# Sync-engine streams written out as straight-line code in the placement, edge and results passes, with a shorter `settle` for constant counts

A Trainium2 kernel in raw Bass, reviewed for correctness before it was run.

## The reference

~~~python
import numpy as np
import jax
import jax.numpy as jnp
def _softmax(x, axis=-1):
    return jax.nn.softmax(x, axis=axis)
def _gelu(x):
    return jax.nn.gelu(x, approximate=True)
def _silu(x):
    return jax.nn.silu(x)
def _sigmoid(x):
    return jax.nn.sigmoid(x)
def _layernorm(x, axis=-1, eps=1e-05):
    m = jnp.mean(x, axis=axis, keepdims=True)
    v = jnp.var(x, axis=axis, keepdims=True)
    return (x - m) / jnp.sqrt(v + eps)
def _scatter_add(tgt, idx, src, axis=0):
    return tgt.at[idx].add(src)
def _segment_sum(src, seg, n):
    return jax.ops.segment_sum(src, seg, n)
kernel_name = 'mk_gnn_resnorm_d2_gnn_r64_12c019'
def setup_inputs(seed: int=0):
    np.random.seed(seed)
    _w = jnp.asarray
    def _rec_inputs():
        import jax
        import jax.numpy as jnp
        _gk = jax.random.key(seed)
        x = 7.22e-05 + 1 * jax.random.normal(jax.random.fold_in(_gk, 1), (100000, 64), jnp.float32)
        src = jax.random.randint(jax.random.fold_in(_gk, 2), (50000,), 0, 100000, jnp.int32)
        dst = jnp.minimum((100000 * jax.random.uniform(jax.random.fold_in(_gk, 3), (50000,)) ** 2.0).astype(jnp.int32), 99999)
        _o = jnp.argsort(dst, stable=True)
        src = src[_o]
        dst = dst[_o]
        return (x, src, dst)
    x, src, dst = _rec_inputs()
    def _L0_gnn_setup():
        import jax, jax.numpy as jnp
        import numpy as np
        N = 2048
        IN_DIM = 64
        OUT_DIM = 64
        K = 6
        E = N * K
        key = jax.random.key(seed)
        k1, k2, k3, k4 = jax.random.split(key, 4)
        x = jax.random.normal(k1, (N, IN_DIM), dtype=jnp.float32)
        W = jax.random.normal(k2, (2 * IN_DIM, OUT_DIM), dtype=jnp.float32) / np.sqrt(2 * IN_DIM)
        b = jax.random.normal(k3, (OUT_DIM,), dtype=jnp.float32) * 0.01
        tgt = jnp.repeat(jnp.arange(N, dtype=jnp.int32), K)
        src = jax.random.randint(k4, (E,), 0, N, dtype=jnp.int32)
        edge_index = jnp.stack([tgt, src], axis=0)
        return {'x': x, 'W': W, 'b': b, 'edge_index': edge_index}
    _L0_gnn_all = _L0_gnn_setup()
    _L0_gnn_in = {k: v for k, v in _L0_gnn_all.items() if k in ('W', 'b')}
    del _L0_gnn_all
    def _L1_gnn_setup():
        import jax, jax.numpy as jnp
        import numpy as np
        N_NODES = 100000
        N_EDGES = 25000
        N_CHANNELS = 64
        HIDDEN_DIM = 32
        POLY_DEGREE = 5
        DEG_CLAMP = 1000000.0
        key = jax.random.key(seed)
        k1, k2, k3, k4, k5, k6 = jax.random.split(key, 6)
        x = jax.random.normal(k1, (N_NODES, N_CHANNELS), dtype=jnp.float32)
        edge_index = jax.random.randint(k2, (2, N_EDGES), 0, N_NODES, dtype=jnp.int32)
        fan1 = N_CHANNELS + 4
        W1 = jax.random.uniform(k3, (HIDDEN_DIM, fan1), jnp.float32, -1.0, 1.0) / np.sqrt(fan1)
        b1 = jax.random.uniform(k4, (HIDDEN_DIM,), jnp.float32, -1.0, 1.0) / np.sqrt(fan1)
        W2 = jax.random.uniform(k5, (POLY_DEGREE + 1, HIDDEN_DIM), jnp.float32, -1.0, 1.0) / np.sqrt(HIDDEN_DIM)
        b2 = jax.random.uniform(k6, (POLY_DEGREE + 1,), jnp.float32, -1.0, 1.0) / np.sqrt(HIDDEN_DIM)
        return {'x': x, 'edge_index': edge_index, 'W1': W1, 'b1': b1, 'W2': W2, 'b2': b2}
    _L1_gnn_all = _L1_gnn_setup()
    _L1_gnn_in = {k: v for k, v in _L1_gnn_all.items() if k in ('W1', 'b1', 'W2', 'b2')}
    del _L1_gnn_all
    return {'x': x, 'src': src, 'dst': dst, 'L0_gnn_W': _L0_gnn_in['W'], 'L0_gnn_b': _L0_gnn_in['b'], 'L1_gnn_W1': _L1_gnn_in['W1'], 'L1_gnn_b1': _L1_gnn_in['b1'], 'L1_gnn_W2': _L1_gnn_in['W2'], 'L1_gnn_b2': _L1_gnn_in['b2']}
def reference(x, src, dst, L0_gnn_W, L0_gnn_b, L1_gnn_W1, L1_gnn_b1, L1_gnn_W2, L1_gnn_b2):
    import jax
    import jax.numpy as jnp
    def _L0_gnn_ref(x, W, b, edge_index):
        import jax, jax.numpy as jnp
        import numpy as np
        N = 2048
        IN_DIM = 64
        OUT_DIM = 64
        K = 6
        E = N * K
        tgt = edge_index[0]
        src = edge_index[1]
        x_i = x[tgt]
        x_j = x[src]
        edge_feat = jnp.concatenate([x_i, x_j - x_i], axis=1)
        h = jax.nn.relu(edge_feat @ W + b)
        out = jax.ops.segment_max(h, tgt, num_segments=x.shape[0], indices_are_sorted=True)
        return jnp.maximum(out, 0.0)
    def _L1_gnn_ref(x, edge_index, W1, b1, W2, b2):
        import jax, jax.numpy as jnp
        import numpy as np
        N_NODES = 100000
        N_EDGES = 25000
        N_CHANNELS = 64
        HIDDEN_DIM = 32
        POLY_DEGREE = 5
        DEG_CLAMP = 1000000.0
        N, C = x.shape
        E = edge_index.shape[1]
        row, col = (edge_index[0], edge_index[1])
        deg = jax.ops.segment_sum(jnp.ones((E,), x.dtype), col, num_segments=N)
        deg_inv_sqrt = jnp.minimum(deg ** (-0.5), DEG_CLAMP)
        deg_inv_sqrt = jnp.where(jnp.isinf(deg_inv_sqrt), 0.0, deg_inv_sqrt)
        norm = deg_inv_sqrt[row] * deg_inv_sqrt[col]
        x_mean = x.mean(axis=0)
        stats = jnp.stack([x.mean(), x.std(ddof=1), jnp.asarray(N, x.dtype), jnp.asarray(E, x.dtype)])
        coeff_in = jnp.concatenate([x_mean, stats])
        h = jax.nn.relu(W1 @ coeff_in + b1)
        coeffs = jax.nn.softmax(W2 @ h + b2)
        result = coeffs[0] * x
        tx = x
        for k in range(1, POLY_DEGREE + 1):
            tx = jax.ops.segment_sum(norm[:, None] * tx[col], row, num_segments=N)
            result = result + coeffs[k] * tx
        return result
    edge_index = jnp.stack([src, dst])
    x = _layernorm(x + _L0_gnn_ref(x, L0_gnn_W, L0_gnn_b, edge_index), axis=-1)
    x = _layernorm(x + _L1_gnn_ref(x, edge_index, L1_gnn_W1, L1_gnn_b1, L1_gnn_W2, L1_gnn_b2), axis=-1)
    return x
_drawn_inputs = setup_inputs
def setup_inputs(seed=0):
    import zlib
    import numpy as np
    out = dict(_drawn_inputs(seed))
    spreads = {}
    factors = {'L0_gnn_b': 8.0}
    for name, (base, spread) in spreads.items():
        noise = np.random.default_rng([zlib.crc32(name.encode()), seed]).standard_normal(out[name].shape)
        drawn = base * np.exp(spread * noise) if base else spread * noise
        out[name] = jnp.asarray(drawn.astype(out[name].dtype))
    for name, factor in factors.items():
        out[name] = (out[name] * factor).astype(out[name].dtype)
    return out
~~~

## The kernel before

This version passed the check below.

Parts that the change does not touch are left out, as marked.

~~~python
from contextlib import ExitStack, contextmanager
import concourse.bass as bass
from concourse import mybir
FP32, FP16, BF16 = mybir.dt.float32, mybir.dt.float16, mybir.dt.bfloat16
I32, U32, U8 = mybir.dt.int32, mybir.dt.uint32, mybir.dt.uint8
ALU = mybir.AluOpType
ACT = mybir.ActivationFunctionType
AX = mybir.AxisListType
ds = bass.ds
P = 128
N = 100000
C = 64
E = 50000
HID = 32
NCOEF = 6
EPS = 1e-5
NEG = -1e30
ROUND = 12582912.0
FAR = float(1 << 20)
NP = 125
NC = N // NP
NR = NC // 2
NROW = 2 * NP
BANK = 512
ET = 392
EB = ET // 4
QB = 50
GT = 4
GPOS = GT * P
NG = 100
NT = NG * GT
NPOS = NG * GPOS
assert E + 2 * GPOS <= NPOS
BLK = 4
ZERO_ROW = NPOS
REC = 408 * P
REC_W = 17
EXT = C + 2
EXTW = C + 5
D_COL = C + 1
KN = 8
KD = 10
NCH = NC // KD
NST = 2 * GT + KN
ROUNDS = 49
TAIL_W = (NPOS + P - ROUNDS * 1024) * 3 * C // P
SPLIT = (0, 112, NP)
EARLY_D = 138
D_GT = 3
LATE = 1
def bc(ap, n):
    return ap.unsqueeze(2).to_broadcast([ap.shape[0], ap.shape[1], n])
@contextmanager
def semaphores(nc):
    held = []
    def sem(name):
        held.append(nc.alloc_semaphore(name))
        return held[-1]
    yield sem
    nc.clear_and_free_semaphores(held)
    nc.all_engine_barrier()
class Names:
    pass
class Chain:
    def __init__(self, eng, sem):
        self.eng, self.sem, self.n = eng, sem, 0
    def __call__(self, instruction):
        instruction.then_inc(self.sem, 1)
        self.n += 1
        self.eng.wait_ge(self.sem, self.n)
def settle(eng, k, *values):
    for v in values:
        eng.lower_val(v)
    eng.wait_ge(k.begun, 1)
    return values
def node_dma(eng, sem, dst, src):
    for a, b in zip(SPLIT, SPLIT[1:]):
        eng.dma_start(dst(a, b), src(a, b)).then_inc(sem, 16)
def build(nc, x, src, dst, W0, b0, W1, b1, W2, b2, out):
    def dram(name, shape, dt):
        return nc.dram_tensor(name, shape, dt).ap()
    d = Names()
    d.x, d.src, d.dst, d.out = x, src, dst, out
    d.W0, d.b0, d.W1, d.b1, d.W2, d.b2 = W0, b0, W1, b1, W2, b2
    d.src_rows = dram("src_rows", [ET * P], FP32)
    d.hi_rows = dram("hi_rows", [ET * P], FP32)
    d.dst_hi_rows = dram("dst_hi_rows", [ET * P], FP32)
    d.rec = dram("rec", [REC, EXT], FP32)
    d.x_ext = dram("x_ext", [N + 1, EXTW], FP32)
    d.factor = dram("factor", [N, 1], FP32)
    d.tab = [dram("tab0", [NPOS + P, 2 * C], FP32), dram("tab1", [NPOS + P, 3 * C], FP32)]
    d.own = dram("own", [NPOS + P, 2 * C], FP32)
    with ExitStack() as keep:
        def sb(name, shape, dt=FP32):
            return keep.enter_context(nc.sbuf_tensor(name, shape, dt))
        k = Names()
# ... lines 97 to 102 left out
        k.begun, k.late_away = nc.alloc_semaphore("begun"), nc.alloc_semaphore("late_away")
        count_and_place(nc, d, k)
        with nc.sbuf_tensor("cont", [C, NPOS + 16], U8) as cont, ExitStack() as scope:
            def sb(name, shape, dt=FP32):
                return scope.enter_context(nc.sbuf_tensor(name, shape, dt))
# ... lines 108 to 111 left out
            with ExitStack() as mixed:
                def mb(name, shape):
                    return mixed.enter_context(nc.sbuf_tensor(f"c_{name}", shape, FP32))
                k.rn, k.dev, k.t = mb("rn", [NP, NC]), mb("dev", [NP, NC]), mb("t", [NP, NC])
                with ExitStack() as summed:
                    k.sums_ps = summed.enter_context(nc.psum_tensor("sums", [KN, BANK], FP32))
                    k.M2, k.total = (summed.enter_context(nc.sbuf_tensor(nm, [P, NG + 1, NST], FP32)) for nm in ("M2", "total"))
                    k.qs, k.qrow = (summed.enter_context(nc.sbuf_tensor(nm, [P, w], FP32)) for nm, w in (("c_q", 2), ("c_qrow", 1)))
# ... lines 120 to 125 left out
            with nc.sbuf_tensor("ahead", [P, ROUNDS * 4 * HT * C], FP32) as k.ahead:
                sum_pass(nc, d, k, "H1", 1, gather=d.tab[1], chunks=(56, NCH), late=ROUNDS - LATE)
                results(nc, d, k)
def count_and_place(nc, d, k):
    with ExitStack() as scope:
        def sb(name, shape, dt=FP32):
            return scope.enter_context(nc.sbuf_tensor(name, shape, dt))
# ... lines 133 to 148 left out
        def sb(name, shape, dt=FP32):
            return front.enter_context(nc.sbuf_tensor(name, shape, dt))
# ... lines 151 to 163 left out
        with (nc.sbuf_tensor("ids", [P, 2, BLK, P], I32) as ids,
              nc.sbuf_tensor("id_rows", [P, 2, BLK, P], FP32) as rows,
              nc.sbuf_tensor("hirow", [P, 2, BLK, P], FP32) as hirow,
              nc.sbuf_tensor("bit", [P, BLK * P], FP32) as bit, nc.sbuf_tensor("high", [P, BLK * P], FP32) as high,
              nc.psum_tensor("tr_ps", [P, 4, BANK], FP32) as tr_ps, nc.Block() as block):
# ... lines 169 to 272 left out
        with ExitStack() as inner:
            isb = lambda name, shape, dt=FP32: inner.enter_context(nc.sbuf_tensor(name, shape, dt))
# ... lines 275 to 281 left out
            cps = [inner.enter_context(nc.psum_tensor(f"cps{w}", [NP, 2, BANK], FP32)) for w in range(3)]
# ... lines 283 to 370 left out
        with ExitStack() as inner:
            isb = lambda name, shape, dt=FP32: inner.enter_context(nc.sbuf_tensor(name, shape, dt))
# ... lines 373 to 385 left out
            fps = [inner.enter_context(nc.psum_tensor(f"fps{s}", [P, 4, QB], FP32)) for s in range(2)]
            aps = inner.enter_context(nc.psum_tensor("aps", [NP, 2, BANK], FP32))
            block = inner.enter_context(nc.Block())
            LAST = EB // 2 - 1
            @block.vector
            def _(dve):
# ... lines 392 to 399 left out
                def classify(i, s, ahead):
# ... lines 401 to 415 left out
                    dve.wait_ge(shifted[s], i + 1)
                    dve.tensor_scalar(near[:, s], moved[:, s], 1.0 / 512, ROUND, ALU.add, ALU.add).then_inc(near_ready[s], 1)
                    if ahead:
                        hot_bytes(i + 1, s)
# ... lines 420 to 479 left out
            def _(sp):
                def load(i, s):
                    twice, = settle(sp, k, i * 2)
                    sp.wait_ge(dist_done[s], twice)
# ... lines 484 to 523 left out
        with ExitStack() as inner:
            isb = lambda name, shape, dt=FP32: inner.enter_context(nc.sbuf_tensor(name, shape, dt))
# ... lines 526 to 529 left out
            offps = inner.enter_context(nc.psum_tensor("offps", [NP, BANK], FP32))
            block = inner.enter_context(nc.Block())
            @block.vector
            def _(dve):
                link = Chain(dve, ych)
                hs, hd = both[:], cnt[:, 2]
                dve.tensor_scalar(k.D[:], hd, 1e-12, None, ALU.max).then_inc(pref_in, 1)
                dve.memset(onesc[:], 1.0)
                link(dve.tensor_scalar(inn[:], hd, 0.0, None, ALU.is_gt))
                link(dve.tensor_tensor(kind[:, 0], near, inn[:], ALU.mult))
                dve.tensor_tensor(kind[:, 1], inn[:], kind[:, 0], ALU.subtract)
                link(dve.tensor_tensor(kind[:, 2], near, kind[:, 0], ALU.subtract))
                for w in range(3):
                    link(dve.tensor_tensor(part1[:, w], hs, kind[:, w], ALU.mult))
# ... lines 544 to 588 left out
        with ExitStack() as inner:
            isb = lambda name, shape, dt=FP32: inner.enter_context(nc.sbuf_tensor(name, shape, dt))
# ... lines 591 to 604 left out
            tps = [inner.enter_context(nc.psum_tensor(f"tps{s}", [NP, 2, BANK], FP32)) for s in range(2)]
            gps = [inner.enter_context(nc.psum_tensor(f"gps{j}", [P, BANK], FP32)) for j in range(4)]
            block = inner.enter_context(nc.Block())
            LAST = EB // 2 - 1
            @block.sync
            def _(sp):
# ... lines 611 to 615 left out
                    node_dma(sp, wide_in[s], lambda a, b: wide[a:b, s, :, 0:C], lambda a, b: by_column[0][a:b, cols, :])
                def widened(i, s):
                    again, = settle(sp, k, i + 1)
                    sp.wait_ge(wide_ready[s], again)
                    cols = ds(i * (2 * KN) + s * KN, KN)
                    node_dma(sp, wide_stored[s], lambda a, b: by_column[1][a:b, cols, :], lambda a, b: wide[a:b, s])
                def rows(i, s):
                    before, twice = settle(sp, k, i, i * 2)
                    sp.wait_ge(rows_used[s], before)
                    sp.wait_ge(dist_done[s], twice)
                    for to, of in ((hibc, d.hi_rows), (srcbc, d.src_rows)):
                        sp.dma_start(to[:, s], of[ds(i * GPOS + s * (ET // 2 * P), GPOS)].partition_broadcast(P)
                                     ).then_inc(rows_in[s], 16)
                for s in range(2):
                    rows(0, s)
                sp.dma_start(d.factor.rearrange("(p c) f -> p (c f)", c=NC), k.D[:]).then_inc(factor_stored, 16)
                sp.wait_ge(wide_blank, 1)
                for s in range(2):
                    widen(0, s)
                rows(1, 0)
                widened(0, 0)
                rows(1, 1)
                widened(0, 1)
                widen(1, 0)
                with sp.Fori(1, LAST) as i:
                    rows(i + 1, 0)
                    widened(i, 0)
                    widen(i, 1)
                    rows(i + 1, 1)
                    widened(i, 1)
                    widen(i + 1, 0)
                widened(LAST, 0)
                widen(LAST, 1)
                widened(LAST, 1)
                widen(LAST + 1, 0)
                widened(LAST + 1, 0)
                widen(LAST + 1, 1)
                widened(LAST + 1, 1)
                for s in range(2):
                    sp.wait_ge(wide_stored[s], (EB // 2 + 1) * 32)
                sp.wait_ge(factor_stored, 16)
            @block.vector
            def _(dve):
                def ranks(i, s):
                    dve.wait_ge(rows_in[s], i * 32 + 32)
                    for j in range(4):
                        t, n = ds(i * 4 + s * (ET // 2) + j, 1), (j + 1) * P
                        last = dve.scalar_tensor_tensor(eq[:, j, 0:n], srcbc[:, s, 0:n], recs[:, t, 1],
                                                        mask[:, GPOS - n:GPOS], ALU.is_equal, ALU.mult,
# ... lines 665 to 684 left out
                def positions(i, s):
# ... lines 686 to 689 left out
                    dve.tensor_tensor(pos[:, s], at[:, s], base[:, s], ALU.add).then_inc(pos_ready[s], 1)
                def turn(i, s, first=False):
                    ranks(i + s, 1 - s)
                    if not first:
                        positions(i + s - 1, 1 - s)
                    hots(i + s, 1 - s)
# ... lines 696 to 703 left out
                hots(0, 0)
                turn(0, 0, first=True)
                turn(0, 1)
                with dve.Fori(1, LAST) as i:
                    for s in range(2):
                        turn(i, s)
# ... lines 710 to 714 left out
            def _(pe):
# ... lines 716 to 726 left out
                high_part(0, 1).then_inc(low_left[0], 1)
                with pe.Fori(0, EB // 2) as i:
                    for s in range(2):
                        pe.wait_ge(hiT_ready[s], i + 1)
# ... lines 731 to 749 left out
            def _(act):
# ... lines 751 to 782 left out
                low(0, 0)
                with act.Fori(0, LAST) as i:
                    for s in range(2):
                        high(1 - s, i + s)
# ... lines 787 to 798 left out
            def _(pool):
# ... lines 800 to 812 left out
                link(pool.tensor_scalar(span[:], span[:], ROUND, None, ALU.subtract))
                link(pool.tensor_scalar(plan[:, 0:1], span[:, 0:1], 1.0, 2.0, ALU.add, ALU.max))
                link(pool.tensor_scalar(plan[:, 7:8], span[:, 3:4], 1.0, None, ALU.max))
                link(pool.tensor_scalar(span[:, 1:2], span[:, 1:2], plan[:, 0:1], None, ALU.max))
                link(pool.tensor_scalar(span[:, 2:3], span[:, 2:3], span[:, 1:2], None, ALU.max))
                link(pool.tensor_tensor(plan[:, 5:6], span[:, 1:2], plan[:, 0:1], ALU.subtract))
                link(pool.tensor_tensor(plan[:, 2:3], span[:, 2:3], plan[:, 5:6], ALU.subtract))
                link(pool.tensor_scalar(plan[:, 1:4:2], plan[:, 0:3:2], 1.0, None, ALU.subtract))
                link(pool.tensor_scalar(plan[:, 4:5], span[:, 2:3], 1.0, float(ROUNDS - LATE), ALU.add, ALU.max))
                link(pool.tensor_tensor(plan[:, 6:7], plan[:, 4:5], plan[:, 2:3], ALU.subtract))
                link(pool.tensor_copy(k.rounds[:], plan[:]))
                with pool.Fori(0, EB // 2) as i:
                    for s in range(2):
                        again, = settle(pool, k, i + 1)
# ... lines 827 to 833 left out
                for s in range(2):
                    pool.wait_ge(scattered[s], EB // 2 * 64)
def staggered(eng, more, ns, *steps, ready=None, early=None, then=None):
    most = max(lag for lag, _ in steps)
    assert most <= ns
    for s in range(ns):
        for lag, step in steps:
            if s >= lag:
                step(0, s - lag)
        if early and s == 1:
            early()
    if then:
        then()
    with eng.Fori(0, more) as i:
        if ready:
            ready(i, i + 1)
        for s in range(ns):
            for lag, step in steps:
                step(i + 1, s - lag) if s >= lag else step(i, s - lag + ns)
    if ready:
        ready(more)
    for s in range(most):
        for lag, step in steps:
            if s < lag:
                step(more, s - lag + ns)
def pipeline(eng, groups, ns, *steps):
    most = max(lag for lag, _, _ in steps)
    head = -(-most // ns)
    assert all(last >= groups - 1 - lag for lag, last, _ in steps)
    def period(t, i=None):
        for lag, last, step in steps:
            g = t - lag
            if i is not None:
                step(i + g // ns, g % ns)
            elif 0 <= g <= last:
                step(g // ns, g % ns)
    for t in range(head * ns):
        period(t)
    with eng.Fori(head, groups // ns) as i:
        for s in range(ns):
            period(s, i)
    for t in range(groups, groups + most):
        period(t)
def edge_pass(nc, d, k):
    NS = 4
    LAST = NG - 3
    assert (NG - 2) * GPOS >= E and NG * KN == NC
    with ExitStack() as scope:
        def sb(nm, shape, dt=FP32):
            return scope.enter_context(nc.sbuf_tensor(f"{nm}_M", shape, dt))
        def ps(nm, shape, n=2):
            return [scope.enter_context(nc.psum_tensor(f"{nm}{s}_M", shape, FP32)) for s in range(n)]
        sem = scope.enter_context(semaphores(nc))
        def slots(*names):
            return [[sem(f"{nm}{s}_M") for s in range(NS)] for nm in names]
        ids = sb("ids", [P, NS, GT, 2])
        behind = sb("behind", [P, NS, GT, 1])
        at = sb("at", [P, NS, GT], U32)
        rows = sb("rows", [P, NS, GT, EXTW])
        pair = sb("pair", [P, NS, GT, 2 * C])
        chunk = sb("chunk", [NP, NS, KN, C])
        st = sb("st", [P, NS, 2 * GT + KN, 6])
        delta, both, std, rstd, shift = (sb(nm, [P, NS, NST]) for nm in ("delta", "both", "std", "rstd", "shift"))
        far_a, far_b = sb("far_a", [P, NS, GT]), sb("far_b", [P, NS, GT])
        ends = sb("ends", [P, NS, GT])
        idle_r = sb("idle_r", [NP, NS, KN])
        xT = sb("xT", [EXT, 2, GPOS])
        pen = sb("pen", [C, 2, GPOS])
# ... lines 902 to 907 left out
        zero = sb("zero", [P, BANK], BF16)
        ru, tu = sb("c_ru", [P, ROUNDS * 4 * HT]), sb("c_tu", [P, ROUNDS * 4 * HT])
        d_at, d_got = sb("d_at", [P, 2, D_GT], U32), sb("d_got", [P, 2, D_GT])
        zT, vT, pT = ps("zT", [C + 1, BANK], 1)[0], ps("vT", [2 * C, BANK]), ps("pT", [P, BANK])
# ... lines 912 to 924 left out
        FAR_ST, CH_ST = slice(0, GT), slice(2 * GT, NST)
        SMALL = 5
        M2c, total_c = k.M2[0:NP, 0:NG, 2 * GT:], k.total[0:NP, 0:NG, 2 * GT:]
        M2u = k.M2[:, 3:3 + LAST + 1, GT:2 * GT]
        def chunks(kept):
            return kept[:].rearrange("p (g n) -> p g n", n=KN)
        def all_squares(eng):
            for s in range(NS):
                eng.wait_ge(M2_done[s], NG // NS + (1 if s == 0 else 0))
        def two_before(eng, i, s, sems):
            if s >= 2:
                eng.wait_ge(sems[s - 2], i + 1)
            else:
                eng.wait_ge(sems[s - 2 + NS], i)
        def tiles(i, s):
# ... lines 940 to 948 left out
        def three_on(i, s):
            return (i, s + 3) if s + 3 < NS else (i + 1, s + 3 - NS)
        def behind_all(i, s):
            return isinstance(i, int) and i * NS + s == NG
        @block.sync
        def _(sp):
            by_column = d.x.rearrange("(p c) f -> p c f", c=NC)
            def load_ids(i, s):
                if not isinstance(i, int) or i:
                    before, = settle(sp, k, i * NS + (s - NS + 1))
                    sp.wait_ge(told, before)
                else:
                    settle(sp, k)
                with nc.allow_non_contiguous_dma(reason="two ids of each record"):
                    sp.dma_start(ids[:, s], d.rec[positions(i, s, 1), C:EXT].rearrange("(j p) f -> p j f", p=P)
                                 ).then_inc(ids_in[s], 16)
                    sp.dma_start(behind[:, s], d.rec[positions(i, s, 2), C + 1:EXT].rearrange("(j p) f -> p j f", p=P)
                                 ).then_inc(ids_in[s], 16)
            def load_x(i, s):
                before, = settle(sp, k, i)
                sp.wait_ge(u_done[s], before)
                sp.dma_start(pair[:, s, :, C:2 * C], d.rec[positions(i, s, 1), 0:C].rearrange("(j p) f -> p j f", p=P)
                             ).then_inc(x_in[s], 16)
            def load_chunk(i, s):
                before, = settle(sp, k, i)
                sp.wait_ge(chunk_summed[s], before)
                node_dma(sp, chunk_in[s], lambda a, b: chunk[a:b, s], lambda a, b: by_column[a:b, columns(i, s), :])
            def give(i, s):
                again, = settle(sp, k, i + 1)
                sp.wait_ge(far_back[s], again)
                sp.wait_ge(row_ready[s], again)
                sp.dma_start(records(d.tab[1], i, s), given[:, s]).then_inc(row_away[s], 16)
                sp.dma_start(records(d.tab[0], i, s), given[:, s, :, 0:2 * C]).then_inc(row_away[s], 16)
                sp.dma_start(records(d.own, i, s), given[:, s, :, C:3 * C]).then_inc(row_away[s], 16)
            pipeline(sp, NG, NS, (0, NG - 1, load_ids), (1, NG - 1, load_chunk), (2, LAST, load_x), (8, LAST, give))
            for s in range(NS):
                sp.wait_ge(row_away[s], (LAST // NS + (1 if s <= LAST % NS else 0)) * 48)
        @block.gpsimd
        def _(pool):
            def gather(i, s):
                again, before = settle(pool, k, i + 1, i)
                pool.wait_ge(ids_ready[s], again)
                pool.wait_ge(zT_done[s], before)
                pool.wait_ge(far_ready[s], before)
                for j in range(GT):
                    pool.indirect_dma_start(
                        out=rows[:, s, j, :], out_offset=None, in_=d.x_ext,
                        in_offset=bass.IndirectOffsetOnAxis(ap=at[:, s, j:j + 1], axis=0),
                    ).then_inc(gathered[s], 16)
            def factors(q, b, known):
                issued, before, known, at_tile = settle(pool, k, q + 1, q, known, q * (2 * D_GT) + b * D_GT)
                pool.wait_ge(told, known)
                pool.wait_ge(d_kept[b], before)
                pool.tensor_copy(d_at[:, b], k.to[:, ds(at_tile, D_GT)]).then_inc(d_ready[b], 1)
                pool.wait_ge(k.begun, 1)
                pool.wait_ge(d_ready[b], issued)
                for j in range(D_GT):
                    pool.indirect_dma_start(
                        out=d_got[:, b, j:j + 1], out_offset=None, in_=d.factor,
# ... lines 1008 to 1017 left out
            for t in range(2, 2 * NS):
                gather((t - 2) // NS, (t - 2) % NS)
            with pool.Fori(2, NG // NS) as i:
                for s in range(NS):
                    gather(*((i, s - 2) if s >= 2 else (i - 1, s - 2 + NS)))
                    if s % 2 == 0:
                        factors(i - 2, s // 2, i * NS + (s - 3))
                    else:
                        factors_kept(i - 2, s // 2)
            for s in range(NS - 2, NS):
                gather(NG // NS - 1, s)
            pool.wait_ge(told, NG)
            with pool.Fori(0, pool.value_load(k.rounds[0:1, 7:8], min_val=1, max_val=(NT - EARLY_D) // D_GT)) as i:
                done = EARLY_D // D_GT // 2 + 1
                issued, landed, at_tile = settle(pool, k, i + done, i * (16 * D_GT) + 16 * D_GT * done, i * D_GT + EARLY_D)
# ... lines 1033 to 1045 left out
        def _(pe):
# ... lines 1047 to 1065 left out
            def turn(i, s):
# ... lines 1067 to 1069 left out
                if s:
                    pe.wait_ge(xT_ready[s - 1], i + 1)
                else:
                    pe.wait_ge(xT_ready[NS - 1], i)
                for j in range(GT):
# ... lines 1075 to 1151 left out
        def _(dve):
# ... lines 1153 to 1210 left out
            def running_max(i, s):
# ... lines 1212 to 1214 left out
                dve.wait_ge(back_done[s], i)
                dve.wait_ge(max_done[prev], i + 1 if s else i)
                dve.tensor_tensor_scan(best[0:C, s], pen[:, s % 2], vT[s % 2][0:C, :], best[0:C, prev, GPOS - 1:GPOS],
                                       ALU.add, ALU.max).then_inc(max_done[s], 1)
            def inverse(i, s):
                dve.wait_ge(std_done[s], i + 1)
                dve.reciprocal(rstd[:, s], std[:, s]).then_inc(small[s], 1)
            def running_sum(i, s):
# ... lines 1223 to 1225 left out
                dve.wait_ge(back_done[s], i)
                dve.wait_ge(sum_done[prev], i + 1 if s else i)
                dve.tensor_tensor_scan(sums[:, s], k.cont[:, positions(i, s)], pT[s % 2][0:C, :],
                                       sums[:, prev, GPOS - 1:GPOS], ALU.mult, ALU.add).then_inc(sum_done[s], 1)
# ... lines 1230 to 1242 left out
            all_squares(dve)
            dve.wait_ge(told, NG)
            link(dve.memset(k.qs[:], 0.0))
            by_group = lambda kept: kept[:].rearrange("p (g n) -> p g n", n=GT)
# ... lines 1247 to 1259 left out
def mixing(nc, d, k):
    F = C + 4
    with ExitStack() as own:
        def sb(nm, shape):
            return own.enter_context(nc.sbuf_tensor(nm, shape, FP32))
# ... lines 1265 to 1271 left out
        cps = own.enter_context(nc.psum_tensor("c_ps", [P, BANK], FP32))
        wide = own.enter_context(nc.psum_tensor("c_wide", [1, BANK], FP32))
# ... lines 1274 to 1283 left out
        def _(dve):
# ... lines 1285 to 1305 left out
            link(dve.scalar_tensor_tensor(prod[:], w1[:], 1.0, cps[0:HID, 0:F], ALU.mult, ALU.mult,
                                          accum_out=h[:, 0:1]))
            dve.tensor_scalar(h[:, 1:2], h[:, 0:1], b1[:], 0.0, ALU.add, ALU.max).then_inc(to_pe, 1)
            dve.wait_ge(of_pe, 4)
            link(dve.tensor_tensor(lg[:, 0:NCOEF], cps[0:1, 0:NCOEF], b2[:], ALU.add))
# ... lines 1311 to 1339 left out
HT = 2
HPOS = HT * P
def rounds_here(eng, k):
    first = eng.value_load(k.rounds[0:1, 0:1], min_val=2, max_val=ROUNDS)
    gap = eng.value_load(k.rounds[0:1, 5:6], min_val=0, max_val=ROUNDS - 2)
    return first, gap
def near_round(i, first, gap, top=ROUNDS - 1):
    if isinstance(i, int):
        return i
    return (i + ((i + (64 - first)) >> 6) * gap).with_bounds(min_val=0, max_val=top)
def other_round(i, first, gap, count):
    return (i + first + ((i + (64 - gap)) >> 6) * (count - first)).with_bounds(min_val=0, max_val=ROUNDS)
def position_rows(table, i, s):
# ... lines 1353 to 1355 left out
def sum_pass(nc, d, k, name, coef, gather, chunks, store=None, late=None):
    NS = 4
    first, final = coef == 5, coef == 1
    width = gather.shape[1]
    with ExitStack() as scope:
        def sb(nm, shape, dt=FP32):
            return scope.enter_context(nc.sbuf_tensor(f"{nm}_{name}", shape, dt))
        def ps(nm, shape):
            return [scope.enter_context(nc.psum_tensor(f"{nm}{s}_{name}", shape, FP32)) for s in range(NS)]
# ... lines 1365 to 1402 left out
        def placed(eng):
# ... lines 1404 to 1406 left out
            return lambda i, top=ROUNDS - 1: near_round(i, first, gap, top)
        def places_ready(eng, place):
            if not final:
                return None
# ... lines 1411 to 1439 left out
        def _(act):
            by_column = (d.x.rearrange("(p c) f -> p c f", c=NC), d.out.rearrange("(p c) f -> p c f", c=NC))
            c0, c1 = chunks
            def columns(i, s):
                return ds(i * (NS * KD) + (s + c0) * KD, KD)
            def load(i, s):
                act.wait_ge(node_away[s], i * 32)
                node_dma(act, node_in[s], lambda a, b: node[a:b, s], lambda a, b: by_column[0][a:b, columns(i, s), :])
# ... lines 1448 to 1472 left out
        def _(dve):
# ... lines 1474 to 1478 left out
            def fetch(i, s):
                dve.wait_ge(gathered[s], i * (HT * 16))
                dve.tensor_copy(at[:, s], k.nd[:, position_tiles(place(i, ROUNDS), s), 1]).then_inc(at_ready[s], 1)
            def fetch_next(i, s):
                fetch(*((i, s + 1) if s + 1 < NS else (i + 1, 0)))
# ... lines 1484 to 1497 left out
            def weigh_both(i, s):
                dve.wait_ge(gathered[s], i * (HT * 16) + HT * 16)
                near = rows[:, s, :, 2 * C:3 * C]
                dve.tensor_tensor(near, near, bc(Dk[:, position_tiles(place(i), s)], C), ALU.mult).then_inc(near_ready[s], 1)
                dve.wait_ge(value_ready[s], i + 1)
                dve.wait_ge(zT_done[s], i)
# ... lines 1504 to 1515 left out
            def running_sum(i, s):
                prev = (s - 1) % NS
                dve.wait_ge(zT_done[s], i + 1)
                dve.wait_ge(backT_done[s], i)
                dve.wait_ge(scanned[prev], i + 1 if s else i)
                dve.tensor_tensor_scan(sums[:, s], k.cont[:, ds(place(i) * (NS * HPOS) + s * HPOS, HPOS)], zT[s][:, 0:HPOS],
                                       sums[:, prev, HPOS - 1:HPOS], ALU.mult, ALU.add).then_inc(scanned[s], 1)
# ... lines 1523 to 1554 left out
            def late_shifts():
# ... lines 1556 to 1558 left out
                dve.scalar_tensor_tensor(l_shift[:], l_total[:], -0.5, l_rstd[:], ALU.mult, ALU.mult).then_inc(l_shift_done, 1)
            extra = dict(early=late_moments, then=late_shifts) if late else {}
            fetch(0, 0)
            if final:
                staggered(dve, more, NS, (0, fetch_next), (2, mix), (4, keep_ahead), (2, weigh_both), (3, running_sum),
                          (2, add_near), ready=places_ready(dve, place), **extra)
            elif first:
                staggered(dve, more, NS, (0, fetch_next), (2, weigh), (4, give_back), (3, running_sum), early=dense_factors)
            else:
                staggered(dve, more, NS, (0, fetch_next), (2, mix), (4, give_back), (2, weigh), (3, running_sum), **extra)
        @block.tensor
# ... lines 1570 to 1587 left out
        def _(sp):
            def load(i, s):
                before, = settle(sp, k, i)
                sp.wait_ge(back_ready[s], before)
                sp.dma_start(own[:, s], position_rows(own_sums, place(i), s)).then_inc(own_in[s], 16)
            def give(i, s):
                again, = settle(sp, k, i + 1)
                sp.wait_ge(back_ready[s], again)
                for table in stores:
                    sp.dma_start(position_rows(table, i, s), back[:, s]).then_inc(away[s], 16)
            if late:
                for of, to in ((0, l_y), (C, l_row)):
                    sp.dma_start(to, d.own[late * NS * HPOS:(late + 1) * NS * HPOS, of:of + C].rearrange("(j p) f -> p j f", p=P)
                                 ).then_inc(l_in, 16)
            n, more, place = rounds(sp), rounds_more(sp), placed(sp)
            if final:
                staggered(sp, more, NS, (0, load), ready=places_ready(sp, place))
            elif first:
                staggered(sp, more, NS, (0, load), (3, give))
            else:
                staggered(sp, more, NS, (0, give))
            if stores:
                landed, = settle(sp, k, n * leaves)
                for s in range(NS):
                    sp.wait_ge(away[s], landed)
def results(nc, d, k):
    NS = 4
    with ExitStack() as scope:
        def sb(nm, shape, dt=FP32):
            return scope.enter_context(nc.sbuf_tensor(f"{nm}_L", shape, dt))
# ... lines 1618 to 1623 left out
        y, res = sb("y", [P, NS, HT, C]), sb("res", [P, NS, HT, C])
        st = sb("st", [P, NS, HT, 6])
        total, delta, both, M2, std, rstd, shift = (
            sb(nm, [P, NS, HT]) for nm in ("total", "delta", "both", "M2", "std", "rstd", "shift"))
        Dc = sb("Dc", [P, NT])
        own_in, y_done, small, M2_done, std_done, shift_done = slots(
            "own_in", "y_done", "small", "M2_done", "std_done", "shift_done")
        to_ready, res_ready, away = slots("to_ready", "res_ready", "away")
        blank = sem("blank_L")
        SMALL = 5
        block = scope.enter_context(nc.Block())
        def rounds(eng):
            return eng.value_load(k.rounds[0:1, 2:3], min_val=2, max_val=ROUNDS)
        def rounds_end(eng):
            return eng.value_load(k.rounds[0:1, 4:5], min_val=ROUNDS - LATE, max_val=ROUNDS + 1)
        def rounds_other(eng):
            return eng.value_load(k.rounds[0:1, 6:7], min_val=1, max_val=ROUNDS - 1)
        @block.sync
        def _(sp):
            def load(i, at, s):
                before, = settle(sp, k, i)
                sp.wait_ge(y_done[s], before)
                sp.dma_start(both_own[:, s], position_rows(d.own, at, s)).then_inc(own_in[s], 16)
            n, (first, gap) = rounds(sp), rounds_here(sp, k)
            with sp.Fori(0, n) as i:
                at = near_round(i, first, gap)
                for s in range(NS):
                    load(i, at, s)
            with sp.Fori(0, rounds_other(sp)) as i:
                at = other_round(i, first, gap, n)
                for s in range(NS):
                    load(i + n, at, s)
        @block.gpsimd
        def _(pool):
            end = rounds_end(pool)
            with pool.Fori(0, end) as i:
                for s in range(NS):
                    again, = settle(pool, k, i + 1)
                    pool.wait_ge(to_ready[s], again)
                    pool.wait_ge(res_ready[s], again)
                    for j in range(HT):
                        pool.indirect_dma_start(
                            out=d.out, out_offset=bass.IndirectOffsetOnAxis(ap=to[:, s, j:j + 1], axis=0),
                            in_=res[:, s, j, :], in_offset=None, bounds_check=N - 1, oob_is_err=False,
                        ).then_inc(away[s], 16)
            landed, = settle(pool, k, end * (HT * 16))
            for s in range(NS):
                pool.wait_ge(away[s], landed)
        @block.scalar
        def _(act):
            def target(i, at, s):
                act.wait_ge(away[s], i * (HT * 16))
                act.activation(to[:, s], k.to[:, position_tiles(at, s)], ACT.Copy).then_inc(to_ready[s], 1)
            def deviation(i, s):
                act.wait_ge(M2_done[s], i + 1)
                act.wait_ge(shift_done[s], i)
# ... lines 1680 to 1687 left out
            def round_of(i, at):
# ... lines 1689 to 1691 left out
                for s in range(NS):
                    target(i, at, s)
                    result(i, s)
            n, (first, gap) = rounds(act), rounds_here(act, k)
            with act.Fori(0, n) as i:
                round_of(i, near_round(i, first, gap))
            with act.Fori(0, rounds_other(act)) as i:
                round_of(i + n, other_round(i, first, gap, n))
        @block.vector
        def _(dve):
            n, (first, gap) = rounds(dve), rounds_here(dve, k)
            used = ROUNDS * NS * HT
            dve.memset(Dc[:, used:], 0.0).then_inc(blank, 1)
            dve.tensor_scalar(Dc[:, 0:used], k.Ds[:, 0:used], k.coef[:, 1:2], None, ALU.mult).then_inc(blank, 1)
# ... lines 1706 to 1739 left out
            def round_of(i, at, make_rows):
# ... lines 1741 to 1746 left out
                for s in range(NS):
                    shifts(i, s)
            with dve.Fori(0, n) as i:
                round_of(i, near_round(i, first, gap), whole_with_ahead)
            with dve.Fori(0, rounds_other(dve)) as i:
                round_of(i + n, other_round(i, first, gap, n), whole_without)
_INS = ['x', 'src', 'dst', 'L0_gnn_W', 'L0_gnn_b', 'L1_gnn_W1', 'L1_gnn_b1', 'L1_gnn_W2', 'L1_gnn_b2']
def kernel(**inputs):
# ... lines 1755 to 1760 left out
    for name in _INS:
        a = _np.ascontiguousarray(inputs[name])
        arrays[f"in_{name}"] = a
        args.append(nc.dram_tensor(f"in_{name}", a.shape, _mybir.dt.from_np(a.dtype), kind="ExternalInput").ap())
    args.append(nc.dram_tensor("out_x", (N, C), _mybir.dt.float32, kind="ExternalOutput").ap())
# ... lines 1766 to 1769 left out
~~~

## The change

The sync engine spends time on loop control, register arithmetic and the extra `k.begun` wait before each transfer. This version unrolls its loops in the record-building block and the edge pass, so indices and wait counts become constants. `settle` then returns constants untouched. In `results`, the two runtime loops become 48 fixed rounds whose table row comes from one closed formula, `place(r)`, plus a short runtime loop for any rounds beyond 48.

~~~diff
--- before.py
+++ after.py
@@ -68,8 +68,10 @@
         instruction.then_inc(self.sem, 1)
         self.n += 1
         self.eng.wait_ge(self.sem, self.n)
 def settle(eng, k, *values):
+    if values and all(isinstance(v, int) for v in values):
+        return values
     for v in values:
         eng.lower_val(v)
     eng.wait_ge(k.begun, 1)
     return values
@@ -636,9 +638,9 @@
                 widened(0, 0)
                 rows(1, 1)
                 widened(0, 1)
                 widen(1, 0)
-                with sp.Fori(1, LAST) as i:
+                for i in range(1, LAST):
                     rows(i + 1, 0)
                     widened(i, 0)
                     widen(i, 1)
                     rows(i + 1, 1)
@@ -873,8 +875,13 @@
         for s in range(ns):
             period(s, i)
     for t in range(groups, groups + most):
         period(t)
+def written_out(groups, ns, *steps):
+    for t in range(groups + max(lag for lag, _, _ in steps)):
+        for lag, last, step in steps:
+            if 0 <= t - lag <= last:
+                step((t - lag) // ns, (t - lag) % ns)
 def edge_pass(nc, d, k):
     NS = 4
     LAST = NG - 3
     assert (NG - 2) * GPOS >= E and NG * KN == NC
@@ -979,9 +986,9 @@
                 sp.wait_ge(row_ready[s], again)
                 sp.dma_start(records(d.tab[1], i, s), given[:, s]).then_inc(row_away[s], 16)
                 sp.dma_start(records(d.tab[0], i, s), given[:, s, :, 0:2 * C]).then_inc(row_away[s], 16)
                 sp.dma_start(records(d.own, i, s), given[:, s, :, C:3 * C]).then_inc(row_away[s], 16)
-            pipeline(sp, NG, NS, (0, NG - 1, load_ids), (1, NG - 1, load_chunk), (2, LAST, load_x), (8, LAST, give))
+            written_out(NG, NS, (0, NG - 1, load_ids), (1, NG - 1, load_chunk), (2, LAST, load_x), (8, LAST, give))
             for s in range(NS):
                 sp.wait_ge(row_away[s], (LAST // NS + (1 if s <= LAST % NS else 0)) * 48)
         @block.gpsimd
         def _(pool):
@@ -1644,16 +1651,21 @@
                 before, = settle(sp, k, i)
                 sp.wait_ge(y_done[s], before)
                 sp.dma_start(both_own[:, s], position_rows(d.own, at, s)).then_inc(own_in[s], 16)
             n, (first, gap) = rounds(sp), rounds_here(sp, k)
-            with sp.Fori(0, n) as i:
-                at = near_round(i, first, gap)
+            end = rounds_end(sp)
+            def place(r):
+                near = r + ((r + (128 - first)) >> 7) * gap
+                other = r - n + first + ((r + (128 - n - gap)) >> 7) * (n - first)
+                return (near + ((r + (128 - n)) >> 7) * (other - near)).with_bounds(min_val=0, max_val=ROUNDS - 1)
+            for r in range(ROUNDS - LATE):
+                at = r if r < 2 else place(r)
                 for s in range(NS):
-                    load(i, at, s)
-            with sp.Fori(0, rounds_other(sp)) as i:
-                at = other_round(i, first, gap, n)
+                    load(r, at, s)
+            with sp.Fori(0, end - (ROUNDS - LATE)) as i:
+                at = place(i + (ROUNDS - LATE))
                 for s in range(NS):
-                    load(i + n, at, s)
+                    load(i + (ROUNDS - LATE), at, s)
         @block.gpsimd
         def _(pool):
             end = rounds_end(pool)
             with pool.Fori(0, end) as i:
~~~

## The check

The check is the build for the chip, then a run in the instruction-level simulator with its race detector on. The run must end, and the outputs must be finite and agree with the reference within bounds. The ways it can end:

A. it passes
B. a data race: two accesses to the same memory (SBUF, PSUM or DRAM) that nothing orders, a PSUM bank conflict among them
C. a semaphore race: a wait that different increments can meet, or an increment or clear that is not ordered with a wait and can change what the wait sees
D. deadlock or hang: instructions wait on each other for ever, whether the build finds the cycle, the simulator stops, or the run times out
E. NaN or inf turns up in an output or on the way
F. wrong values: finite, but they differ from the reference by more than the check allows
G. a read of memory that was never written or still holds another tile's data, or an access out of bounds
H. the build refuses the kernel: no space, an operand or instruction that the hardware rules do not allow, or a check of the builder such as low-precision accumulation
I. the chip stops the program with an error

## The review, before the run

**`settle`.** It now returns early only when every value is an int, so there is no register to lower. The values returned were already the raw ones, so each `wait_ge` sees the same number. What is lost is `eng.wait_ge(k.begun, 1)`. That is one fixed count of 1, used identically on every engine and in every pass, so it names no buffer or trip. The increment of `begun` is not shown. The data waits (`rows_used`, `dist_done`, `told`, `u_done`, `y_done`) all remain. `settle(sp, k)` with no values still waits.

**Record-building block.** `LAST = 98//2 - 1 = 48`, so `range(1, LAST)` has the same 47 trips in the same order. `rows(i + 1, s)` still waits for `rows_used[s] >= i + 1` before refilling a slot. `rows_in` still gains 32 per trip, and the final `wide_stored` wait is still 50*32. The helpers shown already ran with int indices before and after the loop. Safe.

**Edge pass.** The old `pipeline` ran t = 0..7 fixed, 8..99 in the loop and 100..107 fixed.
- `written_out` runs t = 0..107 with the same `0 <= g <= last` test and the same step order.
- The old loop had no `last` test, but at t = 99 `load_x` has g = 97 and `give` has g = 91, both within 97. The traces are therefore equal.
- For `load_ids` with i >= 1, `before` is `4i + s - 3`, as before.
- `behind_all` needs group 100, which these steps never reach.
- The final `row_away` counts agree with 98 gives of 48 each.

**`place(r)`.** The bounds are first in [2, 49], n in [2, 49] and gap in [0, 47].
- All shifted sums stay in [0, 255]: the smallest is 128 - 49 - 47 + 2 = 34. Each shift by 7 therefore gives exactly 0 or 1.
- For r < n the result is `r`, or `r + gap` once r >= first. This equals `near_round`.
- For r >= n it is `r - n + first`, plus `n - first` once r - n >= gap. This equals `other_round(r - n)`.
- `at = r` for r < 2 is right because first >= 2.
- `other - near` can be negative at run time, which is new. It is only multiplied by 0 or 1 and added back, so signed or wrapping arithmetic both give the right row.
- `max_val=ROUNDS - 1` is tighter than the old `ROUNDS`. It is wrong only if `end` is 50.

**Slots in `results`.** `load(r, at, s)` waits for `y_done[s] >= r`, as the old `load(i + n, ...)` did. The old total was n + (end - n) = end. The new total is 48 + (end - 48). `own_in` counts match what the consumers expect.

**Least trusted place:** `sp.Fori(0, end - (ROUNDS - LATE))`.
- `plan[4]` is max(span2 + 1, 48). About half the edges have a near source and about a third of nodes have in-edges. Under that reading span2 is near 33, so `end` is 48 and this loop has zero trips in the ordinary case.
- Every other runtime loop shown keeps its count at 1 or more: `plan[7]` is clamped with `max 1.0`, `rounds_other` has `min_val=1`, and `Dc[:, used:]` is blanked, apparently for a dummy extra round.
- If the loop tested only at the bottom, round 48 would be loaded once more. `y_done >= 48` would be met, `own_in` would gain 16 that nobody waits for, and its clear would be unordered with that increment. A not-equal test would instead hang on `y_done >= 49`. A builder could also refuse a lower bound of zero.
- With a test at the top, nothing happens and the counts are exact. The fixed split at `ROUNDS - LATE`, the declared minimum of `end`, shows that an empty remainder was planned for. No line shown settles the matter.

**Build.** About 46 written-out `place` expressions need short-lived registers. The shared parts are `first`, `gap`, `n`, `end` and a few differences. Pressure looks modest. No SBUF or PSUM allocation changes, and numerics are untouched.

Chances: A 0.60, B 0.03, C 0.13, D 0.07, E 0.01, F 0.04, G 0.03, H 0.08, I 0.01.

Forecast: A.

## The result

The version failed with a semaphore race.

~~~text
SemaphoreRace: Pool (I-15657) clears semaphore 102:own_in0_L from 784 to 0 but is not ordered after these increments of it, which may then land after it:
  SP (I-14911) (incremented it to 784)
~~~

## The repair

A later version passed the same check. Against the failing version:

~~~diff
--- before.py
+++ after.py
@@ -1651,26 +1651,27 @@
                 before, = settle(sp, k, i)
                 sp.wait_ge(y_done[s], before)
                 sp.dma_start(both_own[:, s], position_rows(d.own, at, s)).then_inc(own_in[s], 16)
             n, (first, gap) = rounds(sp), rounds_here(sp, k)
             end = rounds_end(sp)
             def place(r):
                 near = r + ((r + (128 - first)) >> 7) * gap
                 other = r - n + first + ((r + (128 - n - gap)) >> 7) * (n - first)
                 return (near + ((r + (128 - n)) >> 7) * (other - near)).with_bounds(min_val=0, max_val=ROUNDS - 1)
-            for r in range(ROUNDS - LATE):
+            sure = ROUNDS - LATE - 1
+            for r in range(sure):
                 at = r if r < 2 else place(r)
                 for s in range(NS):
                     load(r, at, s)
-            with sp.Fori(0, end - (ROUNDS - LATE)) as i:
-                at = place(i + (ROUNDS - LATE))
+            with sp.Fori(0, end - sure) as i:
+                at = place(i + sure)
                 for s in range(NS):
-                    load(i + (ROUNDS - LATE), at, s)
+                    load(i + sure, at, s)
         @block.gpsimd
         def _(pool):
             end = rounds_end(pool)
             with pool.Fori(0, end) as i:
                 for s in range(NS):
                     again, = settle(pool, k, i + 1)
                     pool.wait_ge(to_ready[s], again)
                     pool.wait_ge(res_ready[s], again)
                     for j in range(HT):
~~~

## Which parts matter

Each of these was run through the same check:

- only the part of the repair at lines 1660 to 1660 (from `for r in range(ROUNDS - LATE):`) of the failing version: deadlocked ("DeadlockException: Deadlock detected! / simulate(): machine quiescent with 5 timeline(s) still parked — deadlock: /   core 0 I-14899: parked on SemWait { wait: SyncWait { sync_type: semaphore, id: 126, ant_name: Some("to_ready0_L"), wait_mode: sem_ge_reg, wait_value: None, wait_reg: Some("Pool_tmp_14895") }, receive_overhead_ns: 8 }")

## Why

**The arithmetic.** `load` adds 16 to `own_in[s]` once per call, and every round calls it once per slot. The tool shows `own_in0_L` at 784 when it is cleared. 784 / 16 = 49, so slot 0 was loaded 49 times.

The fixed part, `for r in range(ROUNDS - LATE):`, makes 48 loads per slot, rounds 0 to 47, which gives 768. The 49th comes from one trip of `with sp.Fori(0, end - (ROUNDS - LATE)) as i:`.

**Why that trip was one too many.** The consumers run `n` rounds and then `rounds_other` rounds. `plan[:, 6:7]` is `plan[4] - plan[2]`, so they run `end` rounds in all. If `end` were 49, the vector engine would have a 49th round that needs this load, and the clear would be ordered after it. The unordered increment therefore points to `end` = 48. The loop's count was then 0, yet its body ran once. So `Fori` runs its body before it tests a runtime count; its definition is not shown, and this is inferred from the count.

**Order of events.**
- With i = 0 the body calls `load(48, at, s)`, which waits for `y_done[s] >= 48`. The 48 real rounds satisfy that, so nothing hangs.
- A DMA into `both_own[:, s]` starts and will add 16 to `own_in[s]`. No engine has a round 48, so nobody waits for 784, and the sync block ends without waiting on `own_in`.
- On leaving the pass, `nc.clear_and_free_semaphores(held)` clears the semaphore from Pool. Nothing orders that clear after the last DMA. In the simulator the increment had already landed ("from 784 to 0"), so the complaint is about the missing order.

All four slots take the extra load; the tool names slot 0. The row read is harmless: `place` is bounded at 48, inside `d.own`.

**The other runtime counts shown are kept at 1 or more.** `plan[7]` is clamped with `1.0, None, ALU.max`. `plan[0]` is at least 2, so `plan[1]` is at least 1. `plan[4]` is at least span2 + 1, which makes `plan[6]` at least 1. Among the counts shown, the new remainder alone has a lower bound of 0, because `rounds_end` declares `min_val=ROUNDS - LATE`.

**The repair.** `sure = ROUNDS - LATE - 1` is 47. The fixed part covers rounds 0 to 46, and the runtime loop covers 47 to `end - 1`, with a count of at least 48 - 47 = 1. At `end` = 48 it makes one legitimate trip, for 768 in total, and the vector engine consumes that load. This is a cure: the surplus DMA no longer exists.

The pieces must go together. With only the range shortened, the version deadlocked. In code order, SP issues rounds 0 to 46 (752 on slot 0) and then enters the loop, still based at 48. Its first trip waits for `y_done[0] >= 48`. The 48th `y_done` should come from the vector engine's round 47, which should need `own_in[0]` at 768. That is the load of round 47, which SP never issues. Pool, parked on `to_ready0_L`, stands downstream of this. The vector engine's `own_in` wait and the increment of `y_done` are in lines left out, so this chain is inferred; the tool message printed gives only Pool's wait. The new loop lines without the shorter range were not run.

The early return in `settle`, the written-out record-building loop, `written_out` in the edge pass and the formula in `place` all stay in the version that passed. They have nothing to do with the fault.

**Not settled.** The value of `end` is not printed. Values of 49 or 50 are not shown to have run.

## On a chip

Yes, it could do harm: the DMA skill page says that the increments arrive as each engine's data lands, so a clear that nothing orders after them can come first and leave a freed semaphore above 0, while that page requires 0 at first DMA use. `results` is the last pass shown, so nothing shown says whether a later user of that semaphore, or of the SBUF slot still being written, would suffer.

## The review in hindsight

The review named the cause but chose another letter. Under its least trusted place it put `sp.Fori(0, end - (ROUNDS - LATE))`, took `end` as 48, and wrote that a loop tested at the bottom would add 16 to `own_in` "that nobody waits for, and its clear would be unordered with that increment". That is the tool's message, yet C got 0.13.

The step that went wrong is: "The fixed split at `ROUNDS - LATE`, the declared minimum of `end`, shows that an empty remainder was planned for." That reads the change as evidence for its own safety. "The new total is 48 + (end - 48)" likewise assumes zero trips without checking.

The review's own remark, "Every other runtime loop shown keeps its count at 1 or more", was the better evidence. It could have been pressed further. The line with `1.0, float(ROUNDS - LATE), ALU.add, ALU.max` adds a whole extra round, which forces `plan[6]` to at least 1. Work of that kind is hard to explain if a zero count were skipped.

Nothing run contradicts its checks of `settle`, `written_out` and `place`; those parts stayed in the version that passed, though `end` at 50 is not shown to have run.

## What to carry to other kernels

When a runtime loop is split into a fixed part and a remainder, work out the smallest count the remainder can have; if it is 0, do not assume that the body is skipped. Where every other runtime count in a kernel is clamped to at least 1, take that as a rule to keep, and leave one sure trip in the loop. A surplus DMA whose wait is already met need not hang: look for an increment that no one waits for before the semaphore is cleared. When the split point moves, move the fixed range, the loop count and the index base together, since changing the range alone deadlocked here.
